# A change to a kernel

A Trainium2 kernel in Tile for eight cores. Each change is traced through the code before it is run; then its result is given, and at the end why.

## The inputs

From the reference program:

~~~python
kernel_name = 'mk_flamingo_gated_d1_seqx_r8_330a80'
~~~

The reference program's inputs, by name, type and shape, before any split over the cores:

~~~text
x: bfloat16 [8, 128, 128]
ctx_1024: bfloat16 [8, 128, 128]
g_xattn: bfloat16 [1]
g_ffn: bfloat16 [1]
L0_xattn_Wq: bfloat16 [128, 128]
L0_xattn_Wk: bfloat16 [128, 128]
L0_xattn_Wv: bfloat16 [128, 128]
L0_xattn_Wo: bfloat16 [128, 128]
L0_ffn_ln_gamma: bfloat16 [128]
L0_ffn_ln_beta: bfloat16 [128]
L0_ffn_router_w: bfloat16 [8, 128]
L0_ffn_gate_up_w: bfloat16 [8, 768, 128]
L0_ffn_down_w: bfloat16 [8, 128, 384]
L0_ffn_shared_gate_up_w: bfloat16 [256, 128]
L0_ffn_shared_down_w: bfloat16 [128, 128]
~~~

## The kernel

This version passes the check below.

~~~python
import concourse.bass as bass
import concourse.tile as tile
from concourse import mybir
from concourse.libnrt import (
    PhysicalAddress,
    get_dma_mask_from_physical,
    logical_to_physical_core_id,
)
F32 = mybir.dt.float32
F32R = mybir.dt.float32r
BF16 = mybir.dt.bfloat16
U32 = mybir.dt.uint32
ACT = mybir.ActivationFunctionType
ALU = mybir.AluOpType
AX = mybir.AxisListType
B = 8
S = 128
D = 128
E = 8
EPS = 1e-5
NEG = -1e9
SCALE = 8 ** -0.5
def input_shard_spec():
    return {
        "x": (("core_a", "core_b", "hbm"), None, None),
        "ctx_1024": (("core_a", "core_b", "hbm"), None, None),
    }
def kernel(tc: tile.TileContext, ins: dict, outs: list) -> None:
    nc = tc.nc
    out = outs[0]
    s, g, sp = nc.scalar, nc.gpsimd, nc.sync
    with tc.sbuf_pool(name="cst", bufs=1) as cst, tc.psum_pool(name="ps", bufs=1) as ps:
        def bank(tag, shape, dt, name):
            return ps.tile(shape, dt, name=name, tag=tag)
        def sb(shape, dt, name):
            return cst.tile(shape, dt, name=name)
        recv = sb([128, 7, 128], BF16, "recv")
        mine = sb([128, 128], BF16, "mine")
        with tc.manual_schedule():
            _compute(tc, ins, nc, bank, sb, mine)
        arrived = tc.alloc_semaphore("arrived")
        sent = tc.alloc_semaphore("sent")
        cleared = tc.alloc_semaphore("cleared")
        gathered = tc.alloc_semaphore("gathered")
        with tc.tile_critical(done={(gathered, 1): [recv, mine]}):
            for arm in g.switch_core_id(n=128):
                rank = arm.logical % 8
                root = PhysicalAddress.from_phys(
                    logical_to_physical_core_id(arm.logical - rank, arm.node_id_4), arm.pa.node_id)
                total = 0
                for r in range(1, 8):
                    src = PhysicalAddress.from_phys(
                        logical_to_physical_core_id(arm.logical - rank + r, arm.node_id_4), arm.pa.node_id)
                    m = get_dma_mask_from_physical(src.phys, root.phys)
                    total += m.bit_count()
                    if r == rank:
                        g.remote_dma(
                            recv[:, rank - 1, :], mine[:], remote_sem=arrived, local_sem=sent,
                            pid=root.pnc, routing_id=root.rid, dma_engine_mask=m)
                        g.memset(recv[:], 0.0).then_inc(cleared, 1)
                        g.wait_ge(cleared, 1)
                        g.wait_ge(sent, m.bit_count())
                if rank == 0:
                    g.wait_ge(arrived, total)
            g.nop().then_inc(gathered, 1)
        s.dma_start(out=out[0], in_=mine[:])
        sp.dma_start(out=out[1:8].rearrange("r q d -> q r d"), in_=recv[:])
def _compute(tc, ins, nc, bank, sb, mine):
    v, s, g, pe, sp = nc.vector, nc.scalar, nc.gpsimd, nc.tensor, nc.sync
    x_sb = sb([128, 128], BF16, "x_sb")
    ctx_sb = sb([128, 128], BF16, "ctx_sb")
    wq = sb([128, 128], BF16, "wq")
    wk_ = sb([128, 128], BF16, "wk_")
    wv = sb([128, 128], BF16, "wv")
    wo = sb([128, 128], BF16, "wo")
    rw = sb([8, 128], BF16, "rw")
    vecs = sb([128, 4], BF16, "vecs")
    sp.dma_start(out=x_sb[:], in_=ins["x"][0])
    s.dma_start(out=ctx_sb[:], in_=ins["ctx_1024"][0])
    s.preload_act_table_set("natural_log_exp_and_others")
    sp.dma_start(out=wk_[:], in_=ins["L0_xattn_Wk"][:, :])
    sp.dma_start(out=wv[:], in_=ins["L0_xattn_Wv"][:, :])
    dif = sb([128, 128], F32, "dif")
    g.iota(dif[:], pattern=[[1, 128]], base=0, channel_multiplier=-1, allow_small_or_imprecise_dtypes=True)
    g.dma_start(out=wq[:], in_=ins["L0_xattn_Wq"][:, :])
    with nc.allow_non_contiguous_dma(reason="per-partition vectors"):
        g.dma_start(out=vecs[:, 2:3], in_=ins["g_xattn"][:].partition_broadcast(128))
        g.dma_start(out=vecs[:, 3:4], in_=ins["g_ffn"][:].partition_broadcast(128))
        g.dma_start(out=wo[:], in_=ins["L0_xattn_Wo"][:, :])
        g.dma_start(out=rw[:], in_=ins["L0_ffn_router_w"][:, :])
        g.dma_start(out=vecs[:, 0:1], in_=ins["L0_ffn_ln_gamma"][:].unsqueeze(1))
        g.dma_start(out=vecs[:, 1:2], in_=ins["L0_ffn_ln_beta"][:].unsqueeze(1))
    guT = sb([128, 1, 6144], BF16, "guT")
    sguT = sb([128, 1, 256], BF16, "sguT")
    dnT = sb([128, 3, 1024], BF16, "dnT")
    sdnT = sb([128, 1, 128], BF16, "sdnT")
    gu = ins["L0_ffn_gate_up_w"][:, :, :].rearrange("e f d -> (e f) d")
    dn = ins["L0_ffn_down_w"][:, :, :].rearrange("e d f -> (e d) f")
    for kind, i in (("h", 0), ("s", 0), ("g", 0), ("d", 0), ("g", 1), ("g", 2), ("d", 1), ("g", 3)):
        if kind == "g":
            sp.dma_start_transpose(out=guT[:, :, 1536 * i:1536 * i + 1536], in_=gu[1536 * i:1536 * i + 1536, :])
        elif kind == "d":
            sp.dma_start_transpose(out=dnT[:, :, 512 * i:512 * i + 512], in_=dn[512 * i:512 * i + 512, :])
        elif kind == "h":
            sp.dma_start_transpose(out=sguT[:], in_=ins["L0_ffn_shared_gate_up_w"][:, :])
        else:
            sp.dma_start_transpose(out=sdnT[:], in_=ins["L0_ffn_shared_down_w"][:, :])
    epst = sb([128, 1], F32, "epst")
    ident = sb([128, 128], BF16, "ident")
    neg_ident = sb([128, 128], BF16, "neg_ident")
    cen = sb([128, 128], BF16, "cen")
    mask_qk = sb([128, 128], BF16, "mask_qk")
    mask_kq = sb([128, 128], BF16, "mask_kq")
    mean_m = sb([128, 128], BF16, "mean_m")
    sel = sb([128, 4], F32, "sel")
    vx = sb([128, 16, 9], BF16, "vx")
    vlo = sb([128, 16, 8], BF16, "vlo")
    epsr = sb([1, 128], F32, "epsr")
    oner = sb([1, 128], F32, "oner")
    v.memset(epst[:], EPS)
    v.memset(epsr[:], EPS * EPS / (1.0 + EPS))
    v.memset(oner[:], 1.0)
    v.memset(mean_m[:], 1.0 / 128)
    v.tensor_scalar(out=ident[:], in0=dif[:], scalar1=0.0, scalar2=None, op0=ALU.is_equal)
    v.tensor_scalar(out=mask_qk[:], in0=dif[:], scalar1=0.0, scalar2=NEG, op0=ALU.is_gt, op1=ALU.mult)
    v.tensor_scalar(out=mask_kq[:], in0=dif[:], scalar1=0.0, scalar2=NEG, op0=ALU.is_lt, op1=ALU.mult)
    v.tensor_scalar(out=neg_ident[:], in0=ident[:], scalar1=-1.0, scalar2=None, op0=ALU.mult)
    v.tensor_scalar(out=cen[:], in0=ident[:], scalar1=-1.0 / 128, scalar2=None, op0=ALU.add)
    v.tensor_reduce(
        out=sel[:].unsqueeze(2), in_=ident[:].rearrange("p (g j c) -> p j g c", g=4, j=4),
        axis=AX.XY, op=ALU.max)
    v.memset(vx[:, :, 8:9], 1.0)
    io = sb([128, 8], F32, "io")
    g.iota(io[:], pattern=[[1, 8]], base=0, channel_multiplier=0, allow_small_or_imprecise_dtypes=True)
    identr = sb([128, 128], F32R, "identr")
    negmean = sb([128, 1], F32R, "negmean")
    g.tensor_copy(out=identr[:], in_=ident[:])
    g.remote_dma_hostgen_rebase()
    sps = []
    for gi in range(4):
        t = bank(f"A{gi}", [128, 4, 128], F32, f"sps{gi}")
        pe.matmul(t[:], lhsT=ident[:], rhs=mask_qk[:].unsqueeze(1).to_broadcast([128, 4, 128]), start=True, stop=False)
        sps.append(t)
    stp = {}
    ST_BANK = {0: "B0", 1: "B2", 2: "B3", 3: "B1"}
    def st_bank(gi):
        stp[gi] = bank(ST_BANK[gi], [128, 4, 128], F32, f"stp{gi}")
    def st_mask(gi, j0=0, j1=4):
        pe.matmul(
            stp[gi][:, j0:j1, :], lhsT=ident[:],
            rhs=mask_kq[:].unsqueeze(1).to_broadcast([128, j1 - j0, 128]), start=j0 == 0, stop=False)
    def keep_warm(t, n):
        for _ in range(n):
            pe.matmul(t[:, 0, :], lhsT=ident[:], rhs=mask_qk[:], start=True, stop=True)
    pcw = bank("B0", [128, 2, 128], BF16, "pcw")
    pwq = bank("B1", [128, 128], BF16, "pwq")
    pxn = bank("B2", [128, 128], BF16, "pxn")
    pk = bank("B3", [128, 4, 128], F32, "pk")
    st = sb([128, 6], F32, "st")
    mv = sb([128, 2], F32, "mv")
    rstd = sb([128, 1], F32, "rstd")
    xn = sb([128, 128], BF16, "xn")
    cT = sb([128, 2, 128], BF16, "cT")
    wqT = sb([128, 128], BF16, "wqT")
    wvT = sb([128, 128], BF16, "wvT")
    wo2 = sb([128, 2, 128], F32R, "wo2")
    xnT = sb([128, 128], BF16, "xnT")
    kx = sb([128, 4, 128], BF16, "kx")
    qT = sb([128, 128], BF16, "qT")
    tg = sb([128, 2], F32, "tg")
    v.bn_stats(out=st[:], in_=x_sb[:])
    v.bn_aggr(out=mv[:], in_=st[:])
    s.activation(out=rstd[:], in_=mv[:, 1:2], func=ACT.Ln, bias=epst[:])
    s.activation(out=rstd[:], in_=rstd[:], func=ACT.Exp, scale=-0.5)
    v.tensor_scalar(out=xn[:], in0=x_sb[:], scalar1=mv[:, 0:1], scalar2=rstd[:], op0=ALU.subtract, op1=ALU.mult)
    pe.transpose(pcw[:, 0, :], ctx_sb[:], ident[:])
    keep_warm(pk, 1)
    pe.transpose(pcw[:, 1, :], wk_[:], ident[:])
    s.copy(out=cT[:], in_=pcw[:])
    keep_warm(pk, 1)
    pe.transpose(pwq[:], wq[:], ident[:])
    s.copy(out=wqT[:], in_=pwq[:])
    keep_warm(pk, 2)
    pe.matmul(pk[:, 0, :], lhsT=cT[:, 1, :], rhs=cT[:, 0, :], start=True, stop=True)
    pe.transpose(pxn[:], xn[:], ident[:])
    s.copy(out=xnT[:], in_=pxn[:])
    v.tensor_tensor(
        out=kx[:],
        in0=pk[:, 0, :].unsqueeze(1).to_broadcast([128, 4, 128]),
        in1=sel[:].unsqueeze(2).to_broadcast([128, 4, 128]),
        op=ALU.mult,
    )
    pwv = bank("B1", [128, 128], BF16, "pwv")
    pe.transpose(pwv[:], wv[:], ident[:])
    s.copy(out=wvT[:], in_=pwv[:])
    st_bank(0)
    st_mask(0, 0, 3)
    pq = bank("B2", [128, 128], F32, "pq")
    pe.matmul(pq[:], lhsT=wqT[:], rhs=xnT[:], start=True, stop=True)
    st_mask(0, 3, 4)
    s.activation(out=tg[:], in_=vecs[:, 2:4], func=ACT.Exp, scale=2.0)
    s.copy(out=qT[:], in_=pq[:])
    v.tensor_scalar(out=tg[:], in0=tg[:], scalar1=1.0, scalar2=None, op0=ALU.add)
    v.reciprocal(out=tg[:], in_=tg[:])
    v.tensor_scalar(out=tg[:], in0=tg[:], scalar1=-2.0, scalar2=1.0, op0=ALU.mult, op1=ALU.add)
    pwo = bank("B1", [128, 2, 128], F32, "pwo")
    pe.matmul(pwo[:, 0, :], lhsT=wo[:], rhs=ident[:], start=True, stop=True)
    pe.matmul(pwo[:, 1, :], lhsT=wo[:], rhs=cen[:], start=True, stop=True)
    s.copy(out=wo2[:], in_=pwo[:])
    woT, woTc = wo2[:, 0, :], wo2[:, 1, :]
    mrow = sb([128, 16], BF16, "mrow")
    pT = sb([128, 16, 128], BF16, "pT")
    for gi in range(4):
        r = slice(32 * gi, 32 * gi + 32)
        pe.matmul(sps[gi][:], lhsT=qT[r, :], rhs=kx[r], start=False, stop=True, tile_position=(32 * gi, 0))
    for gi in range(1, 4):
        st_bank(gi)
        st_mask(gi)
    for j in range(4):
        for gi in range(4):
            r = slice(32 * gi, 32 * gi + 32)
            pe.matmul(
                stp[gi][:, j, :], lhsT=kx[r, j, :], rhs=qT[r, :], start=False, stop=False,
                tile_position=(32 * gi, 0))
    for gi in range(4):
        v.tensor_reduce(out=mrow[:, 4 * gi:4 * gi + 4], in_=sps[gi][:], axis=AX.X, op=ALU.max)
    pv_ = bank("A0", [128, 128], F32, "pv_")
    pv_v = pv_[:].rearrange("p (h c) -> p h c", c=8)
    pe.matmul(pv_[:], lhsT=cT[:, 0, :], rhs=wvT[:], start=True, stop=True)
    s.activation(out=vx[:, :, 0:8], in_=pv_v, func=ACT.Copy, scale=tg[:, 0:1])
    v.scalar_tensor_tensor(
        out=vlo[:], in0=pv_v, scalar=tg[:, 0:1], in1=vx[:, :, 0:8], op0=ALU.mult, op1=ALU.subtract)
    def sub_max(gi):
        for j in range(4):
            h = 4 * gi + j
            pe.matmul(
                stp[gi][:, j, :], lhsT=mrow[:, h:h + 1].to_broadcast([128, 128]), rhs=neg_ident[:],
                start=False, stop=j == 3)
        s.activation(out=pT[:, 4 * gi:4 * gi + 4, :], in_=stp[gi][:], func=ACT.Exp, scale=SCALE)
    o9x = bank("A1", [128, 12, 9], F32, "o9x")
    o9y = bank("A2", [128, 256], F32, "o9y")
    xv = bank("A0", [128, 128], F32, "xv")
    acc = bank("A3", [128, 128], F32, "acc")
    rec = sb([128, 16], F32, "rec")
    o = sb([128, 16, 8], F32R, "o")
    o9y_v = o9y[:, 0:36].rearrange("p (h c) -> p h c", c=9)
    def pv(gi):
        for h in range(4 * gi, 4 * gi + 4):
            dst = o9y_v[:, h - 12, :] if gi == 3 else o9x[:, h, :]
            pe.matmul(dst, lhsT=pT[:, h, :], rhs=vx[:, h, :], start=True, stop=False)
            pe.matmul(dst[:, 0:8], lhsT=pT[:, h, :], rhs=vlo[:, h, :], start=False, stop=True)
    def norm(src, h0, n):
        hs = slice(h0, h0 + n)
        v.reciprocal(out=rec[:, hs], in_=src[:, :, 8])
        v.tensor_tensor(
            out=o[:, hs, :], in0=src[:, :, 0:8], in1=rec[:, hs].unsqueeze(2).to_broadcast([128, n, 8]), op=ALU.mult)
    vecf = sb([128, 2], F32, "vecf")
    gam = sb([128, 1], F32, "gam")
    rwTf = sb([128, 8], F32R, "rwTf")
    rwTg = sb([128, 8], F32R, "rwTg")
    betb = sb([128, 128], F32R, "betb")
    htg = sb([128, 2], F32, "htg")
    g.tensor_scalar(out=negmean[:], in0=mv[:, 0:1], scalar1=-1.0, scalar2=None, op0=ALU.mult)
    g.tensor_copy(out=vecf[:], in_=vecs[:, 0:2])
    g.tensor_scalar(out=gam[:], in0=vecf[:, 0:1], scalar1=float((1.0 + EPS) ** -0.5), scalar2=None, op0=ALU.mult)
    g.tensor_copy(out=betb[:], in_=vecf[:, 1:2].to_broadcast([128, 128]))
    g.tensor_scalar(out=htg[:], in0=tg[:, 1:2].to_broadcast([128, 2]), scalar1=0.5, scalar2=None, op0=ALU.mult)
    sub_max(0)
    sub_max(1)
    sub_max(2)
    pe.matmul(acc[:], lhsT=ident[:], rhs=x_sb[:], start=True, stop=False)
    sub_max(3)
    warm = bank("B0", [128, 4, 128], F32, "warm")
    pv(0)
    pv(1)
    pe.matmul(o9y[:, 64:72], lhsT=rw[:], rhs=ident[0:8, 0:8], start=True, stop=True)
    v.tensor_copy(out=rwTf[:], in_=o9y[:, 64:72])
    v.tensor_scalar(out=rwTg[:], in0=o9y[:, 64:72], scalar1=gam[:], scalar2=None, op0=ALU.mult)
    pe.matmul(xv[:], lhsT=x_sb[:], rhs=ident[:], start=True, stop=False)
    pe.matmul(xv[:], lhsT=negmean[:].to_broadcast([128, 128]), rhs=identr[:], start=False, stop=False)
    pv(2)
    norm(o9x, 0, 12)
    keep_warm(warm, 2)
    pv(3)
    norm(o9y_v, 12, 4)
    keep_warm(warm, 4)
    oT = sb([128, 128], F32R, "oT")
    sq = sb([128, 128], BF16, "sq")
    rs = sb([128, 128], F32, "rs")
    z = sb([128, 128], F32R, "z")
    nT = sb([128, 128], BF16, "nT")
    sdnS = sb([128, 128], BF16, "sdnS")
    g.tensor_scalar(out=sdnS[:], in0=sdnT[:, 0, :], scalar1=tg[:, 1:2], scalar2=None, op0=ALU.mult)
    lv = bank("A1", [128, 2, 128], F32, "lv")
    lps, var = lv[:, 0, 0:8], lv[:, 1, :]
    pe.matmul(o9y[:, 128:256], lhsT=o[:].rearrange("p h c -> p (h c)"), rhs=identr[:], start=True, stop=True)
    v.tensor_copy(out=oT[:], in_=o9y[:, 128:256])
    pe.matmul(var, lhsT=oner[:], rhs=epsr[:], start=True, stop=False)
    keep_warm(warm, 2)
    pe.matmul(xv[:], lhsT=woTc, rhs=oT[:], start=False, stop=True)
    s.activation(out=sq[:], in_=xv[:], func=ACT.Square)
    keep_warm(warm, 4)
    pe.matmul(var, lhsT=mean_m[:], rhs=sq[:], start=False, stop=True)
    s.activation(out=rs[:], in_=var, func=ACT.Ln)
    s.activation(out=rs[:], in_=rs[:], func=ACT.Exp, scale=-0.5)
    s.preload_act_table_set("silu_and_others")
    pe.matmul(acc[:], lhsT=oT[:], rhs=woT, start=False, stop=False)
    pe.matmul(lps, lhsT=betb[:], rhs=rwTf[:], start=True, stop=False)
    keep_warm(warm, 6)
    v.tensor_tensor(out=z[:], in0=xv[:], in1=rs[:], op=ALU.mult)
    v.tensor_scalar(out=nT[:], in0=z[:], scalar1=gam[:], scalar2=vecf[:, 1:2], op0=ALU.mult, op1=ALU.add)
    pe.matmul(lps, lhsT=z[:], rhs=rwTg[:], start=False, stop=True)
    steps, blocks = [], [(e, b) for e in range(7) for b in range(3)]
    steps.append([(8, 0)] + blocks[:3])
    for i, n in ((3, 4), (7, 4), (11, 4), (15, 4), (19, 2)):
        steps.append(blocks[i:i + n])
    steps.append([(7, b) for b in range(3)])
    last = {e: max(i for i, st_ in enumerate(steps) for x in st_ if x[0] == e) for e in range(9)}
    ypa = bank("A1", [128, 4, 128], F32, "ypa")
    ypb = bank("A2", [128, 4, 128], F32, "ypb")
    gps, ups, hs, sgs, ybf = {}, {}, {}, {}, {}
    dc = sb([128, 7, 128], BF16, "dc")
    comb = sb([128, 8], F32, "comb")
    def proj(i, half):
        if i >= len(steps):
            return
        n = len(steps[i])
        tag = ("B2", "B1", "A0")[i % 3] if half == 0 else ("B3", "B0")[i % 2]
        t = bank(tag, [128, n, 128], F32, f"gu{half}_{i}")
        for k, (e, b) in enumerate(steps[i]):
            if e == 8:
                w = sguT[:, 0, 128 * half:128 * half + 128]
            else:
                c0 = e * 768 + half * 384 + b * 128
                w = guT[:, 0, c0:c0 + 128]
            pe.matmul(t[:, k, :], lhsT=w, rhs=nT[:], start=True, stop=True)
        (ups if half else gps)[i] = t
    def silu(i):
        if i >= len(steps):
            return
        sgs[i] = sb([128, len(steps[i]), 128], F32, f"sg{i}")
        s.activation(out=sgs[i][:], in_=gps[i][:], func=ACT.Silu)
    def hmul(i):
        hs[i] = sb([128, len(steps[i]), 128], BF16, f"h{i}")
        v.tensor_tensor(out=hs[i][:], in0=ups[i][:], in1=sgs[i][:], op=ALU.mult)
    def yslot(e):
        return (ypa if e % 2 == 0 else ypb)[:, e // 2, :]
    def down(i):
        for k, (e, b) in enumerate(steps[i]):
            if e == 8:
                pe.matmul(acc[:], lhsT=hs[i][:, k, :], rhs=sdnS[:], start=False, stop=False)
            else:
                pe.matmul(
                    yslot(e), lhsT=hs[i][:, k, :], rhs=dnT[:, b, e * 128:e * 128 + 128], start=b == 0, stop=b == 2)
    def yevac(e):
        ybf[e] = sb([128, 128], BF16, f"y{e}")
        s.copy(out=ybf[e][:], in_=yslot(e))
    def accum(e, stop=False):
        pe.matmul(acc[:], lhsT=dc[:, e, :], rhs=ybf[e][:], start=False, stop=stop)
    proj(0, 0)
    proj(0, 1)
    proj(1, 0)
    proj(1, 1)
    mx = sb([128, 8], F32, "mx")
    ix = sb([128, 8], U32, "ix")
    nb = sb([128, 1], F32, "nb")
    th = sb([128, 8], F32, "th")
    dn_ = sb([128, 8], F32, "dn_")
    ex = sb([128, 8], F32, "ex")
    zs = sb([128, 1], F32, "zs")
    cc = sb([128, 1], F32, "cc")
    u = sb([128, 1], F32, "u")
    ixf = sb([128, 2], F32, "ixf")
    ca = sb([128, 8], F32, "ca")
    cb = sb([128, 8], F32, "cb")
    ms = sb([128, 8], F32, "ms")
    md = sb([128, 8], F32, "md")
    v.max(out=mx[:], in_=lps)
    v.tensor_scalar(out=nb[:], in0=mx[:, 0:1], scalar1=-0.5, scalar2=None, op0=ALU.mult)
    v.max_index(out=ix[:], in_max=mx[:], in_values=lps)
    s.activation(out=th[:], in_=mx[:], func=ACT.Tanh, scale=0.5, bias=nb[:])
    silu(0)
    proj(2, 0)
    silu(1)
    g.tensor_copy(out=ixf[:], in_=ix[:, 0:2])
    g.tensor_scalar(out=ca[:], in0=io[:], scalar1=ixf[:, 0:1], scalar2=htg[:, 0:1], op0=ALU.is_equal, op1=ALU.mult)
    g.tensor_scalar(out=cb[:], in0=io[:], scalar1=ixf[:, 1:2], scalar2=htg[:, 0:1], op0=ALU.is_equal, op1=ALU.mult)
    g.tensor_tensor(out=ms[:], in0=ca[:], in1=cb[:], op=ALU.add)
    g.tensor_tensor(out=md[:], in0=ca[:], in1=cb[:], op=ALU.subtract)
    v.tensor_scalar(out=dn_[:], in0=th[:], scalar1=-1.0, scalar2=1.0, op0=ALU.mult, op1=ALU.add)
    v.reciprocal(out=dn_[:], in_=dn_[:])
    v.scalar_tensor_tensor(out=ex[:], in0=th[:], scalar=1.0, in1=dn_[:], op0=ALU.add, op1=ALU.mult, accum_out=zs[:])
    v.reciprocal(out=zs[:], in_=zs[:])
    v.tensor_scalar(out=cc[:], in0=ex[:, 1:2], scalar1=-0.5, scalar2=0.5, op0=ALU.mult, op1=ALU.add)
    s.activation(out=u[:], in_=cc[:], func=ACT.Tanh, scale=zs[:])
    hmul(0)
    v.scalar_tensor_tensor(out=comb[:], in0=md[:], scalar=u[:], in1=ms[:], op0=ALU.mult, op1=ALU.add)
    for e in range(7):
        g.tensor_tensor(out=dc[:, e, :], in0=ident[:], in1=comb[:, e:e + 1].to_broadcast([128, 128]), op=ALU.mult)
    proj(3, 0)
    silu(2)
    hmul(1)
    evacs, accums = [], []
    for i in range(len(steps)):
        if i == len(steps) - 1:
            while accums:
                accum(accums.pop(0), stop=not accums)
        down(i)
        proj(i + 2, 1)
        proj(i + 4, 0)
        while len(accums) > 1 and i >= 3:
            accum(accums.pop(0))
        for e in evacs:
            yevac(e)
            accums.append(e)
        evacs = [e for e in range(7) if last[e] == i]
        if i == len(steps) - 2:
            for e in evacs:
                yevac(e)
                accums.append(e)
        silu(i + 3)
        if i + 2 < len(steps):
            hmul(i + 2)
    prev = sb([128, 128], F32, "prev")
    s.copy(out=prev[:], in_=acc[:])
    v.scalar_tensor_tensor(out=mine[:], in0=yslot(7), scalar=comb[:, 7:8], in1=prev[:], op0=ALU.mult, op1=ALU.add)
~~~

## The check

Each version is built for the chip and then run in the instruction-level simulator with its race detector on. The run must end, and the outputs must be finite and agree with the reference within bounds. A version can fail by a data race, a semaphore race, a deadlock, NaN or inf, wrong values, a read of memory that it has not written, or a refusal by the build. The simulator fills memory that was never written with NaN and refuses most reads of bytes that still belong to an earlier tile. Tile gives a tile its slot at its first write; tiles of one tag take their slots in the order in which the code first writes them, while other ready work may be reordered; a deadlock over slots is found when the kernel is built. The race detector takes semaphore waits and drains, with what follows from them, as order. Queue order serves between TensorE's matmuls and transposes, except in the row-tile case below; on another engine it does not order a compute instruction's write after an earlier compute instruction's read, whatever the distance. It also counts as data races, when nothing orders them, two engines on one PSUM bank and 32-partition quadrant, reads included; two matmuls from different row tiles of one tiling mode into one bank and quadrant; and two Pool instructions in which different Q7 cores both read or both write the same 16 partitions, the cores being counted from each operand's start partition. A wait on an engine's compute instruction covers its earlier compute instructions. Most reads of SBUF or PSUM bytes last written under another tensor's name are refused, padding included.

## Change 1, to the kernel above

~~~diff
--- before.py
+++ after.py
@@ -113,8 +113,9 @@
     mask_kq = sb([128, 128], BF16, "mask_kq")
     mean_m = sb([128, 128], BF16, "mean_m")
     sel = sb([128, 4], F32, "sel")
-    vx = sb([128, 16, 9], BF16, "vx")
-    vlo = sb([128, 16, 8], BF16, "vlo")
+    vf = sb([128, 4, 4, 8], F32, "vf")
+    vxp = sb([128, 2, 4, 160], BF16, "vxp")
+    ones_e = sb([128, 4, 32], BF16, "ones_e")
     epsr = sb([1, 128], F32, "epsr")
     oner = sb([1, 128], F32, "oner")
     v.memset(epst[:], EPS)
@@ -129,7 +130,10 @@
     v.tensor_reduce(
         out=sel[:].unsqueeze(2), in_=ident[:].rearrange("p (g j c) -> p j g c", g=4, j=4),
         axis=AX.XY, op=ALU.max)
-    v.memset(vx[:, :, 8:9], 1.0)
+    v.memset(ones_e[:], 0.0)
+    for b in range(4):
+        v.memset(ones_e[:, b, 8 * b:8 * b + 8], 1.0)
+    v.memset(vxp[:], 0.0)
     io = sb([128, 8], F32, "io")
     g.iota(io[:], pattern=[[1, 8]], base=0, channel_multiplier=0, allow_small_or_imprecise_dtypes=True)
     identr = sb([128, 128], F32R, "identr")
@@ -207,84 +211,88 @@
     pe.matmul(pwo[:, 0, :], lhsT=wo[:], rhs=ident[:], start=True, stop=True)
     pe.matmul(pwo[:, 1, :], lhsT=wo[:], rhs=cen[:], start=True, stop=True)
     s.copy(out=wo2[:], in_=pwo[:])
+    pv_ = bank("B3", [128, 128], F32, "pv_")
+    pe.matmul(pv_[:], lhsT=cT[:, 0, :], rhs=wvT[:], start=True, stop=True)
+    s.activation(
+        out=vf[:], in_=pv_[:].rearrange("p (g b c) -> p g b c", g=4, b=4), func=ACT.Copy, scale=tg[:, 0:1])
+    vhi = vxp[:, 0].rearrange("p g (b c) -> p g b c", c=40)[:, :, :, 0:8]
+    vlo = vxp[:, 1].rearrange("p g (b c) -> p g b c", c=40)[:, :, :, 0:8]
+    g.tensor_scalar(out=negmean[:], in0=mv[:, 0:1], scalar1=-1.0, scalar2=None, op0=ALU.mult)
+    g.tensor_copy(out=vhi, in_=vf[:])
+    g.tensor_tensor(out=vlo, in0=vf[:], in1=vhi, op=ALU.subtract)
     woT, woTc = wo2[:, 0, :], wo2[:, 1, :]
     mrow = sb([128, 16], BF16, "mrow")
     pT = sb([128, 16, 128], BF16, "pT")
-    for gi in range(4):
-        r = slice(32 * gi, 32 * gi + 32)
-        pe.matmul(sps[gi][:], lhsT=qT[r, :], rhs=kx[r], start=False, stop=True, tile_position=(32 * gi, 0))
-    for gi in range(1, 4):
-        st_bank(gi)
-        st_mask(gi)
-    for j in range(4):
+    def rounds():
+        for i in range(4):
+            for gi in range(4):
+                yield i, gi, (i + gi) % 4, slice(32 * gi, 32 * gi + 32)
+    for i, gi, b, r in rounds():
+        pe.matmul(
+            sps[b][:, gi, :], lhsT=qT[r, :], rhs=kx[r, b, :], start=False, stop=i == 3, tile_position=(32 * gi, 0))
+    for b in (1, 3, 2):
+        st_bank(b)
+        st_mask(b)
+    for i, gi, b, r in rounds():
+        pe.matmul(
+            stp[b][:, gi, :], lhsT=kx[r, b, :], rhs=qT[r, :], start=False, stop=False, tile_position=(32 * gi, 0))
+    for b in range(4):
+        v.tensor_reduce(out=mrow[:, 4 * b:4 * b + 4], in_=sps[b][:], axis=AX.X, op=ALU.max)
+    def sub_max(b):
         for gi in range(4):
-            r = slice(32 * gi, 32 * gi + 32)
+            i = 4 * b + gi
             pe.matmul(
-                stp[gi][:, j, :], lhsT=kx[r, j, :], rhs=qT[r, :], start=False, stop=False,
-                tile_position=(32 * gi, 0))
-    for gi in range(4):
-        v.tensor_reduce(out=mrow[:, 4 * gi:4 * gi + 4], in_=sps[gi][:], axis=AX.X, op=ALU.max)
-    pv_ = bank("A0", [128, 128], F32, "pv_")
-    pv_v = pv_[:].rearrange("p (h c) -> p h c", c=8)
-    pe.matmul(pv_[:], lhsT=cT[:, 0, :], rhs=wvT[:], start=True, stop=True)
-    s.activation(out=vx[:, :, 0:8], in_=pv_v, func=ACT.Copy, scale=tg[:, 0:1])
-    v.scalar_tensor_tensor(
-        out=vlo[:], in0=pv_v, scalar=tg[:, 0:1], in1=vx[:, :, 0:8], op0=ALU.mult, op1=ALU.subtract)
-    def sub_max(gi):
-        for j in range(4):
-            h = 4 * gi + j
-            pe.matmul(
-                stp[gi][:, j, :], lhsT=mrow[:, h:h + 1].to_broadcast([128, 128]), rhs=neg_ident[:],
-                start=False, stop=j == 3)
-        s.activation(out=pT[:, 4 * gi:4 * gi + 4, :], in_=stp[gi][:], func=ACT.Exp, scale=SCALE)
-    o9x = bank("A1", [128, 12, 9], F32, "o9x")
-    o9y = bank("A2", [128, 256], F32, "o9y")
-    xv = bank("A0", [128, 128], F32, "xv")
+                stp[b][:, gi, :], lhsT=mrow[:, i:i + 1].to_broadcast([128, 128]), rhs=neg_ident[:],
+                start=False, stop=gi == 3)
+        s.activation(out=pT[:, 4 * b:4 * b + 4, :], in_=stp[b][:], func=ACT.Exp, scale=SCALE)
+    xv = bank("A0", [128, 136], F32, "xv")
+    den = bank("A1", [128, 128], F32, "den")
+    num = bank("A2", [128, 128], F32, "num")
     acc = bank("A3", [128, 128], F32, "acc")
-    rec = sb([128, 16], F32, "rec")
-    o = sb([128, 16, 8], F32R, "o")
-    o9y_v = o9y[:, 0:36].rearrange("p (h c) -> p h c", c=9)
-    def pv(gi):
-        for h in range(4 * gi, 4 * gi + 4):
-            dst = o9y_v[:, h - 12, :] if gi == 3 else o9x[:, h, :]
-            pe.matmul(dst, lhsT=pT[:, h, :], rhs=vx[:, h, :], start=True, stop=False)
-            pe.matmul(dst[:, 0:8], lhsT=pT[:, h, :], rhs=vlo[:, h, :], start=False, stop=True)
-    def norm(src, h0, n):
-        hs = slice(h0, h0 + n)
-        v.reciprocal(out=rec[:, hs], in_=src[:, :, 8])
-        v.tensor_tensor(
-            out=o[:, hs, :], in0=src[:, :, 0:8], in1=rec[:, hs].unsqueeze(2).to_broadcast([128, n, 8]), op=ALU.mult)
+    def pv(b):
+        for part in range(3):
+            for gi in range(4):
+                r = slice(32 * gi, 32 * gi + 32)
+                if part == 0:
+                    pe.matmul(
+                        den[r, :], lhsT=ones_e[:, b, :], rhs=pT[:, 4 * b + gi, :], start=b == 0, stop=b == 3,
+                        tile_position=(0, 32 * gi))
+                else:
+                    pe.matmul(
+                        num[r, :], lhsT=vxp[:, part - 1, gi, 32 * b:32 * b + 32], rhs=pT[:, 4 * b + gi, :],
+                        start=b == 0 and part == 1, stop=b == 3 and part == 2, tile_position=(0, 32 * gi))
     vecf = sb([128, 2], F32, "vecf")
     gam = sb([128, 1], F32, "gam")
     rwTf = sb([128, 8], F32R, "rwTf")
     rwTg = sb([128, 8], F32R, "rwTg")
     betb = sb([128, 128], F32R, "betb")
     htg = sb([128, 2], F32, "htg")
-    g.tensor_scalar(out=negmean[:], in0=mv[:, 0:1], scalar1=-1.0, scalar2=None, op0=ALU.mult)
     g.tensor_copy(out=vecf[:], in_=vecs[:, 0:2])
     g.tensor_scalar(out=gam[:], in0=vecf[:, 0:1], scalar1=float((1.0 + EPS) ** -0.5), scalar2=None, op0=ALU.mult)
     g.tensor_copy(out=betb[:], in_=vecf[:, 1:2].to_broadcast([128, 128]))
     g.tensor_scalar(out=htg[:], in0=tg[:, 1:2].to_broadcast([128, 2]), scalar1=0.5, scalar2=None, op0=ALU.mult)
     sub_max(0)
     sub_max(1)
+    pe.matmul(xv[:, 128:136], lhsT=rw[:], rhs=ident[0:8, 0:8], start=True, stop=True)
+    pe.matmul(xv[:, 0:128], lhsT=x_sb[:], rhs=ident[:], start=True, stop=False)
+    pe.matmul(xv[:, 0:128], lhsT=negmean[:].to_broadcast([128, 128]), rhs=identr[:], start=False, stop=False)
     sub_max(2)
-    pe.matmul(acc[:], lhsT=ident[:], rhs=x_sb[:], start=True, stop=False)
-    sub_max(3)
-    warm = bank("B0", [128, 4, 128], F32, "warm")
     pv(0)
     pv(1)
-    pe.matmul(o9y[:, 64:72], lhsT=rw[:], rhs=ident[0:8, 0:8], start=True, stop=True)
-    v.tensor_copy(out=rwTf[:], in_=o9y[:, 64:72])
-    v.tensor_scalar(out=rwTg[:], in0=o9y[:, 64:72], scalar1=gam[:], scalar2=None, op0=ALU.mult)
-    pe.matmul(xv[:], lhsT=x_sb[:], rhs=ident[:], start=True, stop=False)
-    pe.matmul(xv[:], lhsT=negmean[:].to_broadcast([128, 128]), rhs=identr[:], start=False, stop=False)
+    sub_max(3)
+    v.tensor_copy(out=rwTf[:], in_=xv[:, 128:136])
+    v.tensor_scalar(out=rwTg[:], in0=xv[:, 128:136], scalar1=gam[:], scalar2=None, op0=ALU.mult)
+    pe.matmul(acc[:], lhsT=ident[:], rhs=x_sb[:], start=True, stop=False)
     pv(2)
-    norm(o9x, 0, 12)
-    keep_warm(warm, 2)
+    warm = bank("B0", [128, 4, 128], F32, "warm")
     pv(3)
-    norm(o9y_v, 12, 4)
-    keep_warm(warm, 4)
+    keep_warm(warm, 6)
     oT = sb([128, 128], F32R, "oT")
+    lden = sb([128, 128], F32, "lden")
+    rden = sb([128, 128], F32, "rden")
+    s.activation(out=lden[:], in_=den[:], func=ACT.Ln)
+    s.activation(out=rden[:], in_=lden[:], func=ACT.Exp, scale=-1.0)
+    v.tensor_tensor(out=oT[:], in0=num[:], in1=rden[:], op=ALU.mult)
     sq = sb([128, 128], BF16, "sq")
     rs = sb([128, 128], F32, "rs")
     z = sb([128, 128], F32R, "z")
@@ -293,12 +301,10 @@
     g.tensor_scalar(out=sdnS[:], in0=sdnT[:, 0, :], scalar1=tg[:, 1:2], scalar2=None, op0=ALU.mult)
     lv = bank("A1", [128, 2, 128], F32, "lv")
     lps, var = lv[:, 0, 0:8], lv[:, 1, :]
-    pe.matmul(o9y[:, 128:256], lhsT=o[:].rearrange("p h c -> p (h c)"), rhs=identr[:], start=True, stop=True)
-    v.tensor_copy(out=oT[:], in_=o9y[:, 128:256])
     pe.matmul(var, lhsT=oner[:], rhs=epsr[:], start=True, stop=False)
     keep_warm(warm, 2)
-    pe.matmul(xv[:], lhsT=woTc, rhs=oT[:], start=False, stop=True)
-    s.activation(out=sq[:], in_=xv[:], func=ACT.Square)
+    pe.matmul(xv[:, 0:128], lhsT=woTc, rhs=oT[:], start=False, stop=True)
+    s.activation(out=sq[:], in_=xv[:, 0:128], func=ACT.Square)
     keep_warm(warm, 4)
     pe.matmul(var, lhsT=mean_m[:], rhs=sq[:], start=False, stop=True)
     s.activation(out=rs[:], in_=var, func=ACT.Ln)
@@ -307,19 +313,19 @@
     pe.matmul(acc[:], lhsT=oT[:], rhs=woT, start=False, stop=False)
     pe.matmul(lps, lhsT=betb[:], rhs=rwTf[:], start=True, stop=False)
     keep_warm(warm, 6)
-    v.tensor_tensor(out=z[:], in0=xv[:], in1=rs[:], op=ALU.mult)
+    v.tensor_tensor(out=z[:], in0=xv[:, 0:128], in1=rs[:], op=ALU.mult)
     v.tensor_scalar(out=nT[:], in0=z[:], scalar1=gam[:], scalar2=vecf[:, 1:2], op0=ALU.mult, op1=ALU.add)
     pe.matmul(lps, lhsT=z[:], rhs=rwTg[:], start=False, stop=True)
-    steps, blocks = [], [(e, b) for e in range(7) for b in range(3)]
-    steps.append([(8, 0)] + blocks[:3])
-    for i, n in ((3, 4), (7, 4), (11, 4), (15, 4), (19, 2)):
-        steps.append(blocks[i:i + n])
-    steps.append([(7, b) for b in range(3)])
+    order = [(e, b) for e in range(6) for b in range(3)] + [(8, 0)] + [(e, b) for e in (6, 7) for b in range(3)]
+    steps, at = [], 0
+    for n in (2, 4, 4, 4, 4, 4, 3):
+        steps.append(order[at:at + n])
+        at += n
     last = {e: max(i for i, st_ in enumerate(steps) for x in st_ if x[0] == e) for e in range(9)}
     ypa = bank("A1", [128, 4, 128], F32, "ypa")
     ypb = bank("A2", [128, 4, 128], F32, "ypb")
     gps, ups, hs, sgs, ybf = {}, {}, {}, {}, {}
-    dc = sb([128, 7, 128], BF16, "dc")
+    dc = sb([128, 6, 128], BF16, "dc")
     comb = sb([128, 8], F32, "comb")
     def proj(i, half):
         if i >= len(steps):
@@ -389,38 +395,55 @@
     g.tensor_tensor(out=md[:], in0=ca[:], in1=cb[:], op=ALU.subtract)
     v.tensor_scalar(out=dn_[:], in0=th[:], scalar1=-1.0, scalar2=1.0, op0=ALU.mult, op1=ALU.add)
     v.reciprocal(out=dn_[:], in_=dn_[:])
+    hmul(0)
     v.scalar_tensor_tensor(out=ex[:], in0=th[:], scalar=1.0, in1=dn_[:], op0=ALU.add, op1=ALU.mult, accum_out=zs[:])
+    silu(2)
+    proj(2, 1)
+    down(0)
+    proj(3, 0)
+    hmul(1)
     v.reciprocal(out=zs[:], in_=zs[:])
     v.tensor_scalar(out=cc[:], in0=ex[:, 1:2], scalar1=-0.5, scalar2=0.5, op0=ALU.mult, op1=ALU.add)
+    hmul(2)
     s.activation(out=u[:], in_=cc[:], func=ACT.Tanh, scale=zs[:])
-    hmul(0)
     v.scalar_tensor_tensor(out=comb[:], in0=md[:], scalar=u[:], in1=ms[:], op0=ALU.mult, op1=ALU.add)
-    for e in range(7):
+    for e in range(6):
         g.tensor_tensor(out=dc[:, e, :], in0=ident[:], in1=comb[:, e:e + 1].to_broadcast([128, 128]), op=ALU.mult)
-    proj(3, 0)
-    silu(2)
-    hmul(1)
-    evacs, accums = [], []
-    for i in range(len(steps)):
-        if i == len(steps) - 1:
-            while accums:
-                accum(accums.pop(0), stop=not accums)
-        down(i)
-        proj(i + 2, 1)
-        proj(i + 4, 0)
-        while len(accums) > 1 and i >= 3:
-            accum(accums.pop(0))
-        for e in evacs:
-            yevac(e)
-            accums.append(e)
-        evacs = [e for e in range(7) if last[e] == i]
-        if i == len(steps) - 2:
-            for e in evacs:
-                yevac(e)
-                accums.append(e)
-        silu(i + 3)
-        if i + 2 < len(steps):
-            hmul(i + 2)
+    proj(3, 1)
+    proj(4, 0)
+    down(1)
+    silu(3)
+    yevac(0)
+    yevac(1)
+    proj(4, 1)
+    proj(5, 0)
+    down(2)
+    hmul(3)
+    silu(4)
+    yevac(2)
+    proj(5, 1)
+    proj(6, 0)
+    down(3)
+    hmul(4)
+    silu(5)
+    yevac(3)
+    accum(0)
+    accum(1)
+    proj(6, 1)
+    accum(2)
+    down(4)
+    hmul(5)
+    silu(6)
+    yevac(4)
+    yevac(5)
+    accum(3)
+    down(5)
+    accum(4)
+    accum(5, stop=True)
+    hmul(6)
     prev = sb([128, 128], F32, "prev")
+    part = sb([128, 128], F32, "part")
     s.copy(out=prev[:], in_=acc[:])
-    v.scalar_tensor_tensor(out=mine[:], in0=yslot(7), scalar=comb[:, 7:8], in1=prev[:], op0=ALU.mult, op1=ALU.add)
+    down(6)
+    v.scalar_tensor_tensor(out=part[:], in0=yslot(6), scalar=comb[:, 6:7], in1=prev[:], op0=ALU.mult, op1=ALU.add)
+    v.scalar_tensor_tensor(out=mine[:], in0=yslot(7), scalar=comb[:, 7:8], in1=part[:], op0=ALU.mult, op1=ALU.add)
~~~

### Trace

1. Hunks in order.
- `vx`/`vlo` give way to `vf` [128,4,4,8] F32, `vxp` [128,2,4,160] BF16 and `ones_e` [128,4,32] BF16, with Vector memsets.
- `pv_` moves from tag A0 to B3; ScalarE writes `vf`, and Pool writes the two halves of `vxp` and an earlier `negmean`.
- The score matmuls into `sps` (A0..A3) and `stp` (B0, B2, B3, B1) are regrouped by `rounds()`; `mrow` and `sub_max` follow.
- `o9x`/`o9y`/`rec`/`o` are replaced by `den` (A1) and `num` (A2), column tiled; `xv` (A0) grows to 136 columns; `warm` (B0) is created later.
- `oT` now comes from `num` times exp(-ln(`den`)).
- `steps` is recut as 2,4,4,4,4,4,3; `dc` shrinks to 6 experts; the closing loop is unrolled; `part` is new.

2. New names. `v.memset(ones_e[:], 0.0)` fills the buffer, then columns 8b..8b+7 of block b become 1. `v.memset(vxp[:], 0.0)` fills `vxp` before Pool writes `vhi` and `vlo`. `vf` is written in full by the activation before `g.tensor_copy(out=vhi, in_=vf[:])`. All Pool operands are in SBUF and start at partition 0, so each Q7 core keeps its own 16 partitions. No unwritten byte is read here.

3. Does the stride of 40 line up with the window of 32? Head (g,b) lies at columns 40b..40b+7 of `vxp`. The window `32 * b:32 * b + 32` sees it at offset 8b: b=0 holds 0..7, b=1 holds 40..47 in 32..63, b=2 holds 80..87 in 64..95, b=3 holds 120..127 in 96..127. No other head enters a window. The output row is 32gi+8b+c, head 4gi+b, the same as the row of `oT` expected by `woT`. `ones_e` selects the same rows in `den`. Values agree.

4. Score loop, by hand. `rounds()` yields (i, gi, b) with b=(i+gi)%4:
- i=0: (gi 0,b 0), (1,1), (2,2), (3,3).
- i=1: (0,1), (1,2), (2,3), (3,0).
- i=2: (0,2), (1,3), (2,0), (3,1).
- i=3: (0,3), (1,0), (2,1), (3,2).
The destination is `sps[b][:, gi, :]` and the position is `tile_position=(32 * gi, 0)`. Each instruction has K=32 and 128 output columns, hence all four quadrants of bank b. Bank A1 (b=1) thus receives row tile 1 at i=0, row tile 0 at i=1, row tile 3 at i=2 and row tile 2 at i=3.

5. In the passing code, `pe.matmul(sps[gi][:], lhsT=qT[r, :], ...)` gave each row tile its own bank, and the `stp` loop wrote `stp[gi]`. So row tile gi only ever met bank gi. The change removes that pairing.

6. Does anything order (i=0, gi=1, bank A1) against (i=1, gi=0, bank A1)? Between them stand (2,2) and (3,3), matmuls of other row tiles into other banks. `qT` and `kx` are both ready before the first round, so no new operand forces a wait within the rounds. No other engine touches `sps` until `v.tensor_reduce`, which follows all rounds. Their column ranges differ (128..255 against 0..127), but the collision unit is bank by quadrant, not address.

7. Could TensorE's queue order do it? The Trainium skill's PSUM page says different row tiles must not access one bank at the same time and that software must keep them apart; two such writes of one tiling mode into one bank and quadrant raise the collision or silently spoil sums. Its TensorE page has matmuls of distinct row groups starting about 4 ns apart. In-order completion leaves their streaming overlapped. Tile gives two TensorE instructions only queue order, which the check accepts except across row tiles. The rotation puts three issue slots between partners; by that spacing, about 12 ns against 128 streamed columns (53 ns warm), they would still overlap. Nothing in the printed lines closes the pair.

8. The second loop has the same form: `stp[b][:, gi, :]` with the same rotation, so B2 (b=1) is written by row tiles 1, 0, 3, 2. The full-array `st_mask` matmuls stand before it, not inside it. These are the same faults again.

9. Column tiles in `pv`: `den[r, :]` and `num[r, :]` have `tile_position=(0, 32 * gi)`, distinct quadrants of one bank with the full 128 rows. Different column tiles may share a bank in disjoint partitions. `start` is raised once per quadrant (b=0, and for `num` part 1), so the clears stay within their own quadrant.

10. `xv`: the router matmul writes columns 128..135 with `start=True`, then columns 0..127 are started. The second start clears bits of the bank but not data, and columns 128..135 receive no further matmul before `rwTf` and `rwTg` read them. Values survive.

11. Slots. B3 goes `pk`, `pv_`, `stp2`, then the `proj` tiles; `pv_` is read by ScalarE before `st_bank(2)` is first written. B0 goes `pcw`, `stp0`, `warm`, then `proj` tiles, and `warm` comes after `sub_max(0)`. A1 goes `sps1`, `den`, `lv`, `ypa`; `lden` reads `den` before `var` is written. No cycle.

12. Tail. 2+4·5+3=25 blocks matches 18+1+6. Step 5 is (8,0),(6,0..2) and step 6 is expert 7. `proj(2, 1)` takes B3 after `hmul(0)`, `proj(3, 1)` takes B0 after `hmul(1)`, `proj(4, 1)` takes B3 after `hmul(2)`, `proj(5, 1)` takes B0 after `hmul(3)`, and `proj(6, 1)` takes B3 after `hmul(4)`; each release is issued earlier. Experts 0..5 are accumulated, 6 and 7 are added from PSUM. `dc` covers the six used.

13. Weighing. Layout, values, flags and slots close. What stays open is steps 4 to 8: different row tiles of one tiling mode write one bank and quadrant without any wait, on every schedule since the code's own order produces it. It first arises at (i=1, gi=0) against (i=0, gi=1) in bank A1. The forecast is a reported data race; the remaining doubt is whether the spacing of the rotation is credited as order.

Verdict before the run: it fails with a data race (chance of passing: 13 in 100).

### Result

The version failed with a data race.

~~~text
concourse.bass_interp.WorkerRaceCondition: Worker process crashed during simulation: 1 (exit code 1), 2 (exit code 1), 3 (exit code 1), 4 (exit code 1), 5 (exit code 1), 6 (exit code 1), 7 (exit code 1), 8 (exit code 1)
Worker 1 raised bass_rust.PsumBankConflict: PSUM bank conflict (core 0): PE WRITE(sps1_175) and the earlier PE WRITE(sps1_175) both use PSUM bank 1, partitions 0-31, and nothing orders them: the earlier instruction is PE instruction #44 and engine PE is only synchronized with PE instructions through #32. PSUM collision: two Tensor Engine matmuls from different row tiles (stationary operands at SBUF partitions 32 and 0, tiling mode 32x128) write the same PSUM bank quadrant (partitions 0-127 and 0-127) without ordering. The PE array runs different row tiles of one tiling mode concurrently; on tr [cut]
Prior Instruction I-241 :  PE Matmult out=[dt.float32@sps1_175_set+128:[[512, 128], [1, 128]]] in=[dt.bfloat16@kx_194_set+16512:[[512, 32], [1, 128]], dt.bfloat16@qT_195_set+4096:[[128, 32], [1, 128]]] start_tensor_calc=False stop_tensor_calc=False tile_size=(32, 128) tile_position=(32, 0) ldweights=False  layer=timed_kernel
Current Instruction I-244 :  PE Matmult out=[dt.float32@sps1_175_set:[[512, 128], [1, 128]]] in=[dt.bfloat16@kx_194_set+128:[[512, 32], [1, 128]], dt.bfloat16@qT_195_set:[[128, 32], [1, 128]]] start_tensor_calc=False stop_tensor_calc=False tile_size=(32, 128) tile_position=(0, 0) ldweights=False  layer=timed_kernel
Prior Instruction Traceback:
File "kernel.py", line 40, in kernel
_compute(tc, ins, nc, bank, sb, mine)
File "kernel.py", line 231, in _compute
pe.matmul(
~~~

## Trying a fix

Steps 4 to 8 found it: I-241 (gi=1, row tile 32) and I-244 (gi=0, row tile 0) both write sps1, PSUM bank 1. Each row tile needs its own bank, in `stp` too; `pv` must then index `pT` by 4 * gi + b, after all four `sub_max` calls.

~~~diff
--- before.py
+++ after.py
@@ -230,5 +230,5 @@
     for i, gi, b, r in rounds():
         pe.matmul(
-            sps[b][:, gi, :], lhsT=qT[r, :], rhs=kx[r, b, :], start=False, stop=i == 3, tile_position=(32 * gi, 0))
+            sps[gi][:, b, :], lhsT=qT[r, :], rhs=kx[r, b, :], start=False, stop=i == 3, tile_position=(32 * gi, 0))
     for b in (1, 3, 2):
         st_bank(b)
@@ -236,5 +236,5 @@
     for i, gi, b, r in rounds():
         pe.matmul(
-            stp[b][:, gi, :], lhsT=kx[r, b, :], rhs=qT[r, :], start=False, stop=False, tile_position=(32 * gi, 0))
+            stp[gi][:, b, :], lhsT=kx[r, b, :], rhs=qT[r, :], start=False, stop=False, tile_position=(32 * gi, 0))
     for b in range(4):
         v.tensor_reduce(out=mrow[:, 4 * b:4 * b + 4], in_=sps[b][:], axis=AX.X, op=ALU.max)
@@ -256,9 +256,9 @@
                 if part == 0:
                     pe.matmul(
-                        den[r, :], lhsT=ones_e[:, b, :], rhs=pT[:, 4 * b + gi, :], start=b == 0, stop=b == 3,
+                        den[r, :], lhsT=ones_e[:, b, :], rhs=pT[:, 4 * gi + b, :], start=b == 0, stop=b == 3,
                         tile_position=(0, 32 * gi))
                 else:
                     pe.matmul(
-                        num[r, :], lhsT=vxp[:, part - 1, gi, 32 * b:32 * b + 32], rhs=pT[:, 4 * b + gi, :],
+                        num[r, :], lhsT=vxp[:, part - 1, gi, 32 * b:32 * b + 32], rhs=pT[:, 4 * gi + b, :],
                         start=b == 0 and part == 1, stop=b == 3 and part == 2, tile_position=(0, 32 * gi))
     vecf = sb([128, 2], F32, "vecf")
@@ -278,7 +278,7 @@
     pe.matmul(xv[:, 0:128], lhsT=negmean[:].to_broadcast([128, 128]), rhs=identr[:], start=False, stop=False)
     sub_max(2)
+    sub_max(3)
     pv(0)
     pv(1)
-    sub_max(3)
     v.tensor_copy(out=rwTf[:], in_=xv[:, 128:136])
     v.tensor_scalar(out=rwTg[:], in0=xv[:, 128:136], scalar1=gam[:], scalar2=None, op0=ALU.mult)
~~~

Row tile gi now meets only bank gi in both score loops, as in the passing kernel, while the rounds and the column tiles of `pv` stay. `mrow` and `pT` now hold head 4gi+b in column 4gi+b, and `pv` reads `pT` so; `sub_max(3)` now precedes `pv(0)`, so no `pT` slot is read unwritten. Slots keep their order. What remains is a second fault hidden behind the first, in the column-tiled sums or the unrolled tail, neither of which has run yet. Chance of passing: 85 in 100.

The patched version passed the check.

The run confirms that one bank per row tile closes the race and that `pv` reads the right heads; the patched version was not run on a chip. It cures the fault and keeps `rounds()` and the column tiles. It gives up `pv(0)` and `pv(1)` ahead of the last `Exp`. The rule does not demand a bank for each row tile, as the try put it: two row tiles may also share a bank and quadrant if a wait orders their writes. The `stp` hunk was not tested alone.

## Why change 1 failed

The Trainium skill's PSUM page gives the deciding rule: different row tiles of one tiling mode may not write one bank and quadrant at the same time, and software must order them. Disjoint columns do not help. Before the change, `sps[gi]` and `stp[gi]` tied each row tile to one bank.

A chip is at risk too: that page measured error 1004 at four or more fp32 columns per matmul, and these write 128. Whether these overlap on silicon was not run.

The trace in hindsight. The forecast was right, and by the real cause. Step 4's table together with step 6 decided it, and step 13 named the pair that was reported.

Recounted: three issue slots at about 4 ns give 12 ns; 128 columns at 2.4 GHz give 53 ns; the blocks 2+4·5+3 make 25; the windows of step 3 hold. Step 7 is too general in one phrase: the spacing of three issue slots holds for the named pair, but other neighbours in one bank come seven apart (row tile 0 at i=1 and row tile 3 at i=2 in bank A1). Its 12 ns is also no measured gap: the 4 ns holds between matmuls of distinct row groups, and the matmul at (i=1, gi=0) also comes after (i=0, gi=0) in its own row group. How far the pair overlaps on silicon is therefore not known; the fault rests on the missing order.

The result settles step 13's doubt: the rotation's spacing counts as no order. The second loop's fault in step 8 does not appear in the printed message; the patched version mends it in the same way, with `stp[gi][:, b, :]`. The column tiles of step 9 and the unrolled tail of step 12 remain in the patched version and passed there.

To carry over. When a change regroups row-tiled matmuls, list the row tile, the PSUM bank and the quadrants written for each instruction: if one bank and quadrant receives two row tiles of one tiling mode with no wait between them, disjoint columns and interleaved issue do not protect it.
